# Feeding the expert layers: plain row loads with TensorE transposes in place of the DMA transpose, and the buffers, PSUM banks and semaphores that go with them

A Trainium2 kernel in raw Bass, reviewed for correctness before it was run.

## The reference

~~~python
import numpy as np
import jax
import jax.numpy as jnp
def _softmax(x, axis=-1):
    return jax.nn.softmax(x, axis=axis)
def _gelu(x):
    return jax.nn.gelu(x, approximate=True)
def _silu(x):
    return jax.nn.silu(x)
def _sigmoid(x):
    return jax.nn.sigmoid(x)
def _layernorm(x, axis=-1, eps=1e-05):
    m = jnp.mean(x, axis=axis, keepdims=True)
    v = jnp.var(x, axis=axis, keepdims=True)
    return (x - m) / jnp.sqrt(v + eps)
def _scatter_add(tgt, idx, src, axis=0):
    return tgt.at[idx].add(src)
def _segment_sum(src, seg, n):
    return jax.ops.segment_sum(src, seg, n)
kernel_name = 'mk_lm_tower_d1_tok_ids1024_r4_ae537c'
def setup_inputs(seed: int=0):
    np.random.seed(seed)
    _w = jnp.asarray
    def _rec_inputs():
        import jax
        import jax.numpy as jnp
        _rk = jax.random.key(seed)
        x = jax.random.randint(jax.random.fold_in(_rk, 1), (2, 2048), 0, 64, jnp.int32)
        return x
    x = _rec_inputs()
    def _L0_tok_setup():
        import jax, jax.numpy as jnp
        import numpy as np
        N_FFT = 64
        HOP = 64
        NUM_FREQ = N_FFT // 2 + 1
        def _stft_mag(sig, window):
            L = sig.shape[1]
            pad = N_FFT // 2
            x = jnp.pad(sig, ((0, 0), (pad, pad)), mode='reflect')
            n_frames = 1 + L // HOP
            idx = jnp.arange(n_frames)[:, None] * HOP + jnp.arange(N_FFT)[None, :]
            frames = x[:, idx] * window
            spec = jnp.fft.rfft(frames, axis=-1)
            r, im = (spec.real, spec.imag)
            m2 = r * r + im * im
            mag = jnp.where(m2 == 0, 0.0, jnp.sqrt(jnp.where(m2 == 0, 1.0, m2)))
            return (mag, n_frames)
        def _linear_interp_last(feat, out_len):
            in_len = feat.shape[-1]
            coord = jnp.clip((jnp.arange(out_len) + 0.5) * (in_len / out_len) - 0.5, 0.0, in_len - 1.0)
            i0 = jnp.floor(coord).astype(jnp.int32)
            i1 = jnp.minimum(i0 + 1, in_len - 1)
            w = (coord - i0).astype(feat.dtype)
            return feat[..., i0] * (1.0 - w) + feat[..., i1] * w
        key = jax.random.key(seed)
        k0, k1, k2 = jax.random.split(key, 3)
        B, L, V, d_model = (2, 256, 64, 256)
        d_emb = int(d_model * 0.7)
        d_stft = d_model - d_emb
        input_ids = jax.random.randint(k0, (B, L), 0, V)
        emb_table = jax.random.normal(k1, (V, d_emb), jnp.float32) * 0.02
        proj_w = jax.random.normal(k2, (d_stft, V * NUM_FREQ), jnp.float32) * 0.02
        proj_b = jnp.zeros((d_stft,), jnp.float32)
        n = jnp.arange(N_FFT, dtype=jnp.float32)
        window = 0.5 * (1.0 - jnp.cos(2.0 * jnp.pi * n / N_FFT))
        return {'input_ids': input_ids, 'emb_table': emb_table, 'proj_w': proj_w, 'proj_b': proj_b, 'window': window}
    _L0_tok_all = _L0_tok_setup()
    _L0_tok_in = {k: v for k, v in _L0_tok_all.items() if k in ('emb_table', 'proj_w', 'proj_b', 'window')}
    del _L0_tok_all
    def _L0_attn_setup():
        import jax, jax.numpy as jnp
        import numpy as np
        H = 256
        W_CTX = 2
        def _local_attention(x, Wq, bq, Wk, bk, Wv, bv):
            B, S, Hd = x.shape
            Q = x @ Wq + bq
            K = x @ Wk + bk
            V = x @ Wv + bv
            w = W_CTX
            win = 2 * w + 1
            idx = jnp.arange(S)[:, None] + jnp.arange(-w, w + 1)[None, :]
            valid = (idx >= 0) & (idx < S)
            idx_c = jnp.clip(idx, 0, S - 1)
            Kw = K[:, idx_c]
            Vw = V[:, idx_c]
            scores = jnp.einsum('bsh,bswh->bsw', Q, Kw) / jnp.sqrt(jnp.float32(Hd))
            scores = jnp.where(valid[None], scores, -jnp.inf)
            probs = jax.nn.softmax(scores, axis=-1)
            return jnp.einsum('bsw,bswh->bsh', probs, Vw)
        key = jax.random.key(seed)
        ks = jax.random.split(key, 7)
        B, S = (4, 512)
        sd = 1.0 / np.sqrt(H)
        inp = {'sequence_output': jax.random.normal(ks[0], (B, S, H), dtype=jnp.float32), 'Wq': jax.random.uniform(ks[1], (H, H), jnp.float32, -sd, sd), 'bq': jax.random.uniform(ks[2], (H,), jnp.float32, -sd, sd), 'Wk': jax.random.uniform(ks[3], (H, H), jnp.float32, -sd, sd), 'bk': jax.random.uniform(ks[4], (H,), jnp.float32, -sd, sd), 'Wv': jax.random.uniform(ks[5], (H, H), jnp.float32, -sd, sd), 'bv': jax.random.uniform(ks[6], (H,), jnp.float32, -sd, sd)}
        return inp
    _L0_attn_all = _L0_attn_setup()
    _L0_attn_in = {k: v for k, v in _L0_attn_all.items() if k in ('Wq', 'bq', 'Wk', 'bk', 'Wv', 'bv')}
    del _L0_attn_all
    def _L0_ffn_setup():
        import math
        import jax, jax.numpy as jnp
        import numpy as np
        E = 8
        K = 2
        CF = 1.25
        D = 256
        F = 512
        B, S = (4, 512)
        key = jax.random.key(seed)
        ks = jax.random.split(key, 8)
        sd = 1.0 / math.sqrt(D)
        sf = 1.0 / math.sqrt(F)
        return {'x': jax.random.normal(ks[0], (B, S, D), jnp.float32), 'router_w': jax.random.normal(ks[1], (D, E), jnp.float32) * sd, 'router_b': jnp.zeros((E,), jnp.float32), 'w1': jax.random.normal(ks[2], (E, D, F), jnp.float32) * sd, 'b1': jax.random.normal(ks[3], (E, F), jnp.float32) * 0.01, 'w2': jax.random.normal(ks[4], (E, F, D), jnp.float32) * sf, 'b2': jax.random.normal(ks[5], (E, D), jnp.float32) * 0.01}
    _L0_ffn_all = _L0_ffn_setup()
    _L0_ffn_in = {k: v for k, v in _L0_ffn_all.items() if k in ('router_w', 'router_b', 'w1', 'b1', 'w2', 'b2')}
    del _L0_ffn_all
    return {'x': x, 'L0_tok_emb_table': _L0_tok_in['emb_table'], 'L0_tok_proj_w': _L0_tok_in['proj_w'], 'L0_tok_proj_b': _L0_tok_in['proj_b'], 'L0_tok_window': _L0_tok_in['window'], 'L0_attn_Wq': _L0_attn_in['Wq'], 'L0_attn_bq': _L0_attn_in['bq'], 'L0_attn_Wk': _L0_attn_in['Wk'], 'L0_attn_bk': _L0_attn_in['bk'], 'L0_attn_Wv': _L0_attn_in['Wv'], 'L0_attn_bv': _L0_attn_in['bv'], 'L0_ffn_router_w': _L0_ffn_in['router_w'], 'L0_ffn_router_b': _L0_ffn_in['router_b'], 'L0_ffn_w1': _L0_ffn_in['w1'], 'L0_ffn_b1': _L0_ffn_in['b1'], 'L0_ffn_w2': _L0_ffn_in['w2'], 'L0_ffn_b2': _L0_ffn_in['b2']}
def reference(x, L0_tok_emb_table, L0_tok_proj_w, L0_tok_proj_b, L0_tok_window, L0_attn_Wq, L0_attn_bq, L0_attn_Wk, L0_attn_bk, L0_attn_Wv, L0_attn_bv, L0_ffn_router_w, L0_ffn_router_b, L0_ffn_w1, L0_ffn_b1, L0_ffn_w2, L0_ffn_b2):
    import jax
    import jax.numpy as jnp
    def _L0_tok_ref(input_ids, emb_table, proj_w, proj_b, window):
        import jax, jax.numpy as jnp
        import numpy as np
        N_FFT = 64
        HOP = 64
        NUM_FREQ = N_FFT // 2 + 1
        def _stft_mag(sig, window):
            L = sig.shape[1]
            pad = N_FFT // 2
            x = jnp.pad(sig, ((0, 0), (pad, pad)), mode='reflect')
            n_frames = 1 + L // HOP
            idx = jnp.arange(n_frames)[:, None] * HOP + jnp.arange(N_FFT)[None, :]
            frames = x[:, idx] * window
            spec = jnp.fft.rfft(frames, axis=-1)
            r, im = (spec.real, spec.imag)
            m2 = r * r + im * im
            mag = jnp.where(m2 == 0, 0.0, jnp.sqrt(jnp.where(m2 == 0, 1.0, m2)))
            return (mag, n_frames)
        def _linear_interp_last(feat, out_len):
            in_len = feat.shape[-1]
            coord = jnp.clip((jnp.arange(out_len) + 0.5) * (in_len / out_len) - 0.5, 0.0, in_len - 1.0)
            i0 = jnp.floor(coord).astype(jnp.int32)
            i1 = jnp.minimum(i0 + 1, in_len - 1)
            w = (coord - i0).astype(feat.dtype)
            return feat[..., i0] * (1.0 - w) + feat[..., i1] * w
        B, L = input_ids.shape
        V = emb_table.shape[0]
        word_embeds = emb_table[input_ids]
        sig = jax.nn.one_hot(input_ids, V, dtype=jnp.float32)
        sig = jnp.transpose(sig, (0, 2, 1)).reshape(B * V, L)
        mag, T = _stft_mag(sig, window)
        feat = mag.reshape(B, V, T, NUM_FREQ).transpose(0, 3, 1, 2)
        feat = feat.reshape(B, NUM_FREQ * V, T)
        up = _linear_interp_last(feat, L)
        stft_feat = jnp.transpose(up, (0, 2, 1))
        stft_enc = stft_feat @ proj_w.T + proj_b
        return jnp.concatenate([word_embeds, stft_enc], axis=-1)
    def _L0_attn_ref(sequence_output, Wq, bq, Wk, bk, Wv, bv):
        import jax, jax.numpy as jnp
        import numpy as np
        H = 256
        W_CTX = 2
        def _local_attention(x, Wq, bq, Wk, bk, Wv, bv):
            B, S, Hd = x.shape
            Q = x @ Wq + bq
            K = x @ Wk + bk
            V = x @ Wv + bv
            w = W_CTX
            win = 2 * w + 1
            idx = jnp.arange(S)[:, None] + jnp.arange(-w, w + 1)[None, :]
            valid = (idx >= 0) & (idx < S)
            idx_c = jnp.clip(idx, 0, S - 1)
            Kw = K[:, idx_c]
            Vw = V[:, idx_c]
            scores = jnp.einsum('bsh,bswh->bsw', Q, Kw) / jnp.sqrt(jnp.float32(Hd))
            scores = jnp.where(valid[None], scores, -jnp.inf)
            probs = jax.nn.softmax(scores, axis=-1)
            return jnp.einsum('bsw,bswh->bsh', probs, Vw)
        return _local_attention(sequence_output, Wq, bq, Wk, bk, Wv, bv)
    def _L0_ffn_ref(x, router_w, router_b, w1, b1, w2, b2):
        import math
        import jax, jax.numpy as jnp
        import numpy as np
        E = 8
        K = 2
        CF = 1.25
        D = 256
        F = 512
        B, S = (4, 512)
        b, s, d = x.shape
        xf = x.reshape(-1, d)
        T = b * s
        A = T * K
        cap = max(1, int(math.ceil(CF * A / E)))
        logits = xf @ router_w + router_b
        probs = jax.nn.softmax(logits, axis=-1)
        topk_p, topk_i = jax.lax.top_k(probs, K)
        topk_p = topk_p / jnp.clip(topk_p.sum(-1, keepdims=True), 1e-09)
        a_tok = jnp.repeat(jnp.arange(T), K)
        a_exp = topk_i.reshape(-1)
        a_w = topk_p.reshape(-1)
        order = jnp.argsort(a_exp)
        se, st, sw = (a_exp[order], a_tok[order], a_w[order])
        counts = jnp.bincount(se, length=E)
        starts = jnp.cumsum(counts) - counts
        rank = jnp.arange(A) - starts[se]
        keep = rank < cap
        slot = jnp.where(keep, se * cap + rank, E * cap)
        buf = jnp.zeros((E * cap + 1, d), x.dtype).at[slot].set(xf[st])
        buf = buf[:-1].reshape(E, cap, d)
        h = jax.nn.gelu(jnp.einsum('ecd,edf->ecf', buf, w1) + b1[:, None, :], approximate=False)
        eo = jnp.einsum('ecf,efd->ecd', h, w2) + b2[:, None, :]
        eo_flat = jnp.concatenate([eo.reshape(E * cap, d), jnp.zeros((1, d), x.dtype)], axis=0)
        w = jnp.where(keep, sw, 0.0)[:, None]
        out = jnp.zeros_like(xf).at[st].add(eo_flat[slot] * w)
        return out.reshape(b, s, d)
    h = _L0_tok_ref(x, L0_tok_emb_table, L0_tok_proj_w, L0_tok_proj_b, L0_tok_window)
    h = h + _L0_attn_ref(_layernorm(h, axis=-1), L0_attn_Wq, L0_attn_bq, L0_attn_Wk, L0_attn_bk, L0_attn_Wv, L0_attn_bv)
    h = h + _L0_ffn_ref(_layernorm(h, axis=-1), L0_ffn_router_w, L0_ffn_router_b, L0_ffn_w1, L0_ffn_b1, L0_ffn_w2, L0_ffn_b2)
    return h
_drawn_inputs = setup_inputs
def setup_inputs(seed=0):
    import zlib
    import numpy as np
    out = dict(_drawn_inputs(seed))
    spreads = {'L0_tok_proj_b': (0.0, 0.1), 'L0_ffn_router_b': (0.0, 0.1)}
    factors = {'L0_attn_Wq': 8.0,
     'L0_attn_bq': 38.272,
     'L0_attn_Wk': 8.0,
     'L0_attn_bk': 64.0,
     'L0_ffn_b1': 8.0,
     'L0_ffn_b2': 7.482}
    for name, (base, spread) in spreads.items():
        noise = np.random.default_rng([zlib.crc32(name.encode()), seed]).standard_normal(out[name].shape)
        drawn = base * np.exp(spread * noise) if base else spread * noise
        out[name] = jnp.asarray(drawn.astype(out[name].dtype))
    for name, factor in factors.items():
        out[name] = (out[name] * factor).astype(out[name].dtype)
    return out
~~~

## The kernel before

This version passed the check below.

Parts that the change does not touch are left out, as marked.

~~~python
from contextlib import ExitStack
import numpy as np
import concourse.bass as bass
from concourse import mybir
ALU = mybir.AluOpType
ACT = mybir.ActivationFunctionType
AX = mybir.AxisListType
F32 = mybir.dt.float32
F16 = mybir.dt.float16
BF16 = mybir.dt.bfloat16
I32 = mybir.dt.int32
P = 128
B, L = 2, 2048
TOK = B * L
V, NF, FR = 64, 33, 33
H, DE = 256, 179
DS = H - DE
NFP = 17
KZ = V + FR + 1
GRP, NG = 512, TOK // 512
NT = TOK // P
TPG = GRP // P
WCTX = 2
WIN = GRP + 2 * WCTX
KEYS = P + 2 * WCTX
EVEN = KZ - 2
HW = WIN // 2
OW = H + 8 + 1
E, FF = 8, 512
CAP = 1280
ST = CAP // P
HS = ST // 2
HALF = HS * P
CH = HALF // 2
FT = FF // P
STAGES = 10
EXTRA = 384
XB = 3
GB = 4
HALVES = 2 * E
RING = 16
ROW = H + 16
META = E + 1
FAR = 32768.0
CHUNKS = ((0, 2), (2, 2), (4, 2), (6, 1), (7, 1))
EPS = 1e-5
DFT_SCALE = 256.0
X_SCALE = 16.0
W_SCALE = 256.0
FRAMES_PER_BANK = 512 // (2 * NFP)
C_DFT = 0
C_IOTA = C_DFT + 4 * NFP
C_PART = C_IOTA + P
C_ID = C_PART + 1
C_TRI = C_ID + P
C_SUM = C_TRI + P
C_ROW97 = C_SUM + (NG // 2) ** 2
C_TOK = C_ROW97 + KZ
C_PREF = C_TOK + NT
C_BASE = C_PREF + E
C_LIM = C_BASE + E
C_DUMP = C_LIM + E
C_PAD = C_DUMP + 2 * NT
NCONST = C_PAD + ST
def wait(eng, sem, value):
    if isinstance(value, int) and value <= 0:
        return
    eng.wait_ge(sem, value)
def build(nc, ids_frames, ids_win, window, emb, proj_w, proj_b, wq, wk, wv, bqk, bv, wr, br,
          w1, b1, w2, b2, consts, frames_of, masks, out):
    with ExitStack() as ctx:
        def sb(name, shape, dt=F32):
            return ctx.enter_context(nc.sbuf_tensor(name, shape, dt))
        def sem(name):
            return ctx.enter_context(nc.semaphore(name))
        w1s = sb("w1s", [P, 2, E, 2, FF], F16)
        w2s = sb("w2s", [P, 2, E, FT, H], F16)
        b1s = sb("b1s", [P, E, FT])
        con = sb("con", [P, NCONST])
        slots = sb("slots", [P, 2, NT], I32)
        counts = sb("counts", [P, NT, E], BF16)
        before = sb("before", [P, E])
        before_b = sb("before_b", [P, E], BF16)
        base_b = sb("base_b", [P, E], BF16)
        meta = sb("meta", [P, HALVES, HS, META], I32)
        tri_b = sb("tri_b", [P, P], BF16)
        ones_b = sb("ones_b", [P, P], BF16)
        sixteen = sb("sixteen", [P, TPG])
        reg_h = sb("reg_h", [P, NT * OW])
        reg_z = sb("reg_z", [P, NG * WIN + RING * ROW])
        reg_w = sb("reg_w", [P, 2048])
        reg_a = sb("reg_a", [P, 8960])
        reg_p = sb("reg_p", [P, 2 * TPG * H])
        reg_r = sb("reg_r", [P, 896])
        def carve(region, at, parts, dims, dt=F32, first=0):
            size = {F32: 4, I32: 4, F16: 2, BF16: 2}[dt]
            n = int(np.prod(dims))
            words = (n * size + 3) // 4
            ap = region[first:first + parts, at:at + words]
            if dt != F32:
                ap = ap.bitcast(dt)
            if len(dims) > 1:
                names = [f"d{i}" for i in range(len(dims))]
                ap = ap.rearrange(f"p ({' '.join(names)}) -> p {' '.join(names)}",
                                  **{m: d for m, d in zip(names[1:], dims[1:])})
            return ap
        onehot = carve(reg_h, 0, P, [B * FR, V], F16)
        sq = carve(reg_h, 2112, P, [B * FR, 2, NFP])
        sq_floor = carve(reg_h, 2112, P, [B * FR * NFP])
        m2 = carve(reg_h, 4356, P, [B * FR, NFP])
        root = carve(reg_h, 5478, P, [B * FR, NFP])
        mag = carve(reg_h, 6600, P, [NFP, B * FR])
        pw = carve(reg_a, 0, P, [NFP, DS])
        hc = reg_h[:, :].rearrange("p (t c) -> p t c", c=OW)
        hT = carve(reg_h, 0, P, [2, 2, FT, HALF], F16)
        y = carve(reg_h, 5120, P, [2, HS, H])
        gel = carve(reg_a, 0, P, [GB, CH])
        assert 7680 <= NT * OW and 6600 + NFP * B * FR <= NT * OW
        zall = carve(reg_z, 0, KZ, [NG, WIN])
        ids = carve(reg_z, NG * WIN, V, [NG, WIN], I32)
        x2w = carve(reg_z, NG * WIN, P, [RING, ROW])
        x2i = carve(reg_z, NG * WIN, P, [RING, ROW], I32)
        x2 = carve(reg_z, NG * WIN, P, [RING, 2 * ROW], F16)
        xT = carve(reg_z, 0, P, [XB, 4, HALF], F16)
        metaf = meta[:, :, :, :].bitcast(F32)
        assert XB * 4 * HALF // 2 <= NG * WIN
        stage = [carve(reg_w, 2 * FF * n, P, [2 * FF]) if n < 2 else
                 carve(reg_h, 2 * FF * (n - 2), P, [2 * FF]) for n in range(STAGES)]
        stage += stage[:2 * E - STAGES]
        mask = carve(reg_a, 0, P, [4, TPG, KEYS])
        used = 4 * TPG * KEYS
        def work(parts, dims, dt=F32):
            nonlocal used
            ap = carve(reg_a, used, parts, dims, dt)
            used += (int(np.prod(dims)) * (2 if dt in (F16, BF16) else 4) + 3) // 4
            return ap
        u = work(KZ, [WIN])
        zq = work(KZ, [GRP])
        gT = work(KZ, [GRP])
        sm = work(P, [TPG, KEYS])
        pr = work(P, [TPG, KEYS])
        zm, zm_odd = (carve(reg_a, used - k * TPG * KEYS, KZ, [2, HW]) for k in (1, 2))
        prT = work(P, [GRP])
        prE = work(2 * WCTX, [TPG, 32])
        ut = work(P, [TPG + 1, KZ])
        yT = work(KZ, [GRP])
        inv_std = work(KZ, [2, WIN])
        sd = work(NG // 2, [2, HW])
        rinv = work(NG // 2, [2, HW])
# ... lines 150 to 154 left out
        warm = work(P, [2])
        assert used <= 8960
        qT, kT, tvT = (carve(reg_a, 4 * TPG * KEYS + k, P, [2, B, KZ]) for k in (
            WIN + GRP, WIN, WIN + 2 * GRP + 2 * TPG * KEYS))
        cut = 0
        def route(dims, dt=F32):
# ... lines 161 to 169 left out
        newly = route([E])
        assert cut <= 896
        stats = sb("stats", [P, NT, 6])
        gap, var2, half_v, seed = (sb(n, [P, NT]) for n in ("gap", "var2", "half_v", "seed"))
# ... lines 174 to 188 left out
        wd_hi = carve(reg_h, 7856, P, [2, 2 * NFP], F16)
        wd16 = carve(reg_h, 7890, P, [2, 2 * NFP], F16)
        bv_s = carve(reg_h, 8192, 1, [H])
        pbs = carve(reg_h, 8192, P, [DS])
# ... lines 193 to 196 left out
        bank = [ctx.enter_context(nc.psum_tensor(f"bank{i}", [P, 512], F32)) for i in range(8)]
        bank_s = [bank[0], bank[1]]
        ranks = bank[5][:, 0:8 * E]
        slot_rows = nc.dram_tensor("slot_rows", [E * CAP + 2 * TOK, ROW], F32, kind="Internal").ap()
        slot_x = slot_rows.bitcast(F16)
        inv_dram = nc.dram_tensor("inv_rows", [NG, WIN], F32, kind="Internal").ap()
        ld_con_first = sem("ld_con_first")
# ... lines 204 to 216 left out
            "v_done", "v_chain", "tb_centred", "b_done", "b_ready"))
        tvT_done, tvT_ready, lr_done, tabs_ready = (sem(n) for n in (
            "tvT_done", "tvT_ready", "lr_done", "tabs_ready"))
        z_ready, mz_done, zm_ready, zm_used, sd_ready, rinv_ready, inv_landed, one_landed = (sem(n) for n in (
            "z_ready", "mz_done", "zm_ready", "zm_used", "sd_ready", "rinv_ready", "inv_landed", "one_landed"))
        u_ready, g_done, g_ready, s_done, masked, max_ready, nmax_ready = (sem(n) for n in (
            "u_ready", "g_done", "g_ready", "s_done", "masked", "max_ready", "nmax_ready"))
        exp_done, rec_ready, probs_ready, ut_done, ut_ready, pt_done = (sem(n) for n in (
            "exp_done", "rec_ready", "probs_ready", "ut_done", "ut_ready", "pt_done"))
        prT_ready, mix_done, mix_ready, zq_ready, o_done, hc_ready = (sem(n) for n in (
            "prT_ready", "mix_done", "mix_ready", "zq_ready", "o_done", "hc_ready"))
        stats_ready = sem("stats_ready")
        hout_ready, scaled, pair_hi, stage_free = (sem(n) for n in (
            "hout_ready", "scaled", "pair_hi", "stage_free"))
        var_chain, r_ready, x_hi, x_lo, rows_sent, fill_ready, filled = (sem(n) for n in (
            "var_chain", "r_ready", "x_hi", "x_lo", "rows_sent", "fill_ready", "filled"))
        rt_chain, logits_ready, exps_ready, counts_ready, ranks_done, ranks_read, slots_ready = (sem(n) for n in (
            "rt_chain", "logits_ready", "exps_ready", "counts_ready", "ranks_done", "ranks_read", "slots_ready"))
        l1_done, gelu_done, hi_ready, lo_ready = (sem(n) for n in (
            "l1_done", "gelu_done", "hi_ready", "lo_ready"))
        y_done, y_scaled, y_ready, b2_ready, misc_ready = (sem(n) for n in (
            "y_done", "y_scaled", "y_ready", "b2_ready", "misc_ready"))
        sent_low = [sem(f"sent_low{c}") for c in range(len(CHUNKS))]
        sent_high = [sem(f"sent_high{c}") for c in range(len(CHUNKS))]
        landed = [sem(f"landed{j}") for j in range(XB)]
        hout_sent = [sem(f"hout_sent{j}") for j in range(2)]
        scattered = [sem(f"scattered{j}") for j in range(2)]
        iota_f = con[:, C_IOTA:C_IOTA + P]
        part_f = con[:, C_PART:C_PART + 1]
        ident = con[:, C_ID:C_ID + P]
        def chunk_tiles(c):
            first, n = CHUNKS[c]
            return range(TPG * first, TPG * (first + n))
        def ended(g):
            return [c for c, (first, n) in enumerate(CHUNKS) if first + n - 1 == g]
        def chunk_of(n):
            return next(c for c in range(len(CHUNKS)) if n in chunk_tiles(c))
        w1_v = w1.rearrange("e (k p) f -> p e k f", p=P)
# ... lines 255 to 263 left out
        def _(sp):
# ... lines 265 to 297 left out
            def spread_inverse(g):
                wait(sp, u_ready, 2 * (g - 1))
                wait(sp, inv_landed, 32 * g)
                src = inv_dram[g:g + 1, :]
                sp.dma_start(inv_std[0:EVEN, g % 2, :], src.partition_broadcast(EVEN)).then_inc(inv_landed, 16)
# ... lines 303 to 308 left out
            spread_inverse(0)
            spread_inverse(1)
            send_inverse(1)
            spread_inverse(2)
            spread_inverse(3)
            for g in range(NG):
                if 4 <= g + 3 < NG:
                    spread_inverse(g + 3)
                send_residual(g)
            for j in range(2):
                sp.wait_ge(hout_sent[j], 8 * NG)
            sp.dma_start(b2s, b2.partition_broadcast(P)).then_inc(ld_b2, 16)
            for c in range(len(CHUNKS)):
                sp.wait_ge(sent_low[c], 16 * len(chunk_tiles(c)))
            for k in range(HALVES):
                if k == 2:
                    for c in range(len(CHUNKS)):
                        sp.wait_ge(sent_high[c], 16 * len(chunk_tiles(c)))
                wait(sp, l1_done, 8 * (k - XB + 1))
                sp.dma_start_transpose(out=xT[:, k % XB, :, :],
                                       in_=slot_x[k * HALF:(k + 1) * HALF, 0:2 * H]).then_inc(landed[k % XB], 16)
                sp.dma_start(meta[:, k, :, :],
                             slot_rows.bitcast(I32)[k * HALF:(k + 1) * HALF, H:H + META].rearrange(
                                 "(s p) c -> p s c", p=P)).then_inc(landed[k % XB], 16)
        @block.gpsimd
        def _(pool):
            nc.gpsimd.memset(ta[:, :, :], 0.0).then_inc(t_zero, 1)
            nc.gpsimd.memset(tb[:, :, :], 0.0).then_inc(t_zero, 1)
            nc.gpsimd.memset(sixteen[:, :], X_SCALE).then_inc(t_zero, 1)
            def pair_low(n):
                dst = (w1s, w2s)[n % 2]
                pool.wait_ge(pair_hi, n + 1)
                nc.gpsimd.tensor_tensor(dst[:, 1, n // 2, :, :].rearrange("p k c -> p (k c)"), stage[n],
                                        dst[:, 0, n // 2, :, :].rearrange("p k c -> p (k c)"),
                                        ALU.subtract).then_inc(stage_free, 1)
            for n in range(2 * E):
                pair_low(n)
            pool.wait_ge(filled, 16 * (E + 1))
            def send_rows(c, side, tiles=None):
                pool.wait_ge(slots_ready, c + 1)
                for n in tiles or chunk_tiles(c):
                    pool.wait_ge(x_lo, n + 1)
                    nc.gpsimd.indirect_dma_start(
                        out=slot_rows,
                        out_offset=bass.IndirectOffsetOnAxis(ap=slots[:, side, n:n + 1], axis=0),
                        in_=x2w[:, n % RING, :], in_offset=None).then_inc((sent_low, sent_high)[side][c], 16)
            for c in (0, 1):
                send_rows(c, 0)
# ... lines 357 to 363 left out
            for j in range(2):
                pool.wait_ge(hout_sent[j], 8 * NG)
            for k in range(HALVES):
                pool.wait_ge(landed[k % XB], 32 * (k // XB + 1))
                for j in range(2):
                    wait(pool, scattered[j], 80 * (k // 2))
                for s in range(HS):
                    pool.wait_ge(y_ready, HS * k + s + 1)
                    nc.gpsimd.indirect_dma_start(
                        out=out.rearrange("t p c -> (t p) c"),
# ... lines 374 to 378 left out
        def _(act):
            act.wait_ge(t_zero, 3)
            nc.scalar.activation(warm[:, 0:1], sixteen[:, 0:1], ACT.Sqrt)
            def pair_high(n):
                act.wait_ge(ld_stage[n % STAGES], 16 * (n // STAGES + 1))
                nc.scalar.activation(stage[n], stage[n], ACT.Copy, scale=W_SCALE).then_inc(scaled, 1)
                act.wait_ge(scaled, n + 1)
                nc.scalar.activation((w1s, w2s)[n % 2][:, 0, n // 2, :, :].rearrange("p k c -> p (k c)"), stage[n],
                                     ACT.Copy).then_inc(pair_hi, 1)
            for c, (first, n) in enumerate(chunks):
                act.wait_ge(dft_done, c + 1)
# ... lines 390 to 397 left out
            nc.scalar.activation(mall[:, :, :].rearrange("p b k -> p (b k)"), bank[5][0:KZ, 0:B * KZ],
                                 ACT.Copy).then_inc(m_ready, 1)
            pair_high(2)
            act.wait_ge(q_done, 1)
            nc.scalar.activation(qT[:, :, :, :].rearrange("p j b k -> p (j b k)"), bank[6][:, 0:2 * B * KZ],
                                 ACT.Copy).then_inc(qk_copied, 1)
            act.wait_ge(k_done, 1)
            nc.scalar.activation(kT[:, :, :, :].rearrange("p j b k -> p (j b k)"), bank[7][:, 0:2 * B * KZ],
                                 ACT.Copy).then_inc(qk_copied, 1)
            pair_high(3)
            pair_high(4)
            act.wait_ge(b_done, 1)
            nc.scalar.activation(ball[:, :, :].rearrange("p b k -> p (b k)"), bank[4][0:KZ, 0:B * KZ],
                                 ACT.Copy, scale=H ** -0.5).then_inc(b_ready, 1)
            for half in range(2):
                for n in (range(5, 8), range(8, 12))[half]:
                    pair_high(n)
                act.wait_ge(zm_used, NG // 2 * (half + 1))
                wait(act, rinv_ready, half)
                for hf in range(2):
                    nc.scalar.activation(sd[:, hf, :], bank[2 + hf][0:NG // 2, 0:HW], ACT.Sqrt, scale=1.0 / H,
# ... lines 419 to 425 left out
            def copy_g(g):
                act.wait_ge(g_done, g + 1)
                wait(act, s_done, g)
                nc.scalar.activation(gT, bank[4][0:KZ, :], ACT.Copy).then_inc(g_ready, 1)
            def copy_ut(g):
                act.wait_ge(ut_done, g + 1)
                wait(act, mix_done, g)
                nc.scalar.activation(ut[:, 0:TPG, :].rearrange("p t k -> p (t k)"), bank[5][:, 0:TPG * KZ],
                                     ACT.Copy).then_inc(ut_ready, 1)
                nc.scalar.activation(ut[0:2 * WCTX, TPG, :], bank[5][0:2 * WCTX, TPG * KZ:(TPG + 1) * KZ],
                                     ACT.Copy).then_inc(ut_ready, 1)
            def exps(g, t):
                if t == 0:
                    act.wait_ge(nmax_ready, g + 1)
                    wait(act, pt_done, g)
                nc.scalar.activation(pr[:, t, :], sm[:, t, :], ACT.Exp, bias=nmx[:, t:t + 1],
                                     accum_out=psum_row[:, t:t + 1]).then_inc(exp_done, 1)
            def copy_prT(g):
                act.wait_ge(pt_done, g + 1)
                wait(act, mix_done, g)
                nc.scalar.activation(prT, bank[3][:, :], ACT.Copy).then_inc(prT_ready, 1)
                nc.scalar.activation(prE.rearrange("p t q -> p (t q)"), bank[7][0:2 * WCTX, EXTRA:EXTRA + TPG * 32],
                                     ACT.Copy).then_inc(prT_ready, 1)
            def rows_high(c, tiles):
                act.wait_ge(r_ready, c + 1)
# ... lines 451 to 458 left out
            def residual_rows(g):
                wait(act, hout_sent[g % 2], 16 * (g // 2))
                for t in range(TPG):
                    n = TPG * g + t
# ... lines 463 to 469 left out
            def attend(g):
                more, more2 = g + 1 < NG, g + 2 < NG
                act.wait_ge(mix_done, g + 1)
                wait(act, o_done, TPG * g)
                nc.scalar.activation(yT, bank[2][0:KZ, :], ACT.Copy).then_inc(mix_ready, 1)
                if more:
                    copy_ut(g + 1)
# ... lines 477 to 480 left out
                for t, then_exps in enumerate(((0, 1), (2, 3), (), ())):
                    n = TPG * g + t
                    act.wait_ge(o_done, n + 1)
                    nc.scalar.activation(hc[:, n, :], bank[6 + t % 2][:, 0:OW], ACT.Copy).then_inc(hc_ready, 1)
                    if more:
                        for to in then_exps:
# ... lines 487 to 496 left out
                    tiles = chunk_tiles(c)
                    rows_high(c, tiles if len(tiles) == TPG else tiles[:6])
                residual_rows(g)
            copy_g(0)
            pair_high(12)
            copy_ut(0)
            for t in range(TPG):
                exps(0, t)
            pair_high(13)
            copy_prT(0)
            copy_g(1)
            pair_high(14)
            pair_high(15)
            for g in range(NG):
                attend(g)
            last = len(CHUNKS) - 1
            route_exps(last)
            rows_high(last, chunk_tiles(last))
            def gelus(k):
                e = k // 2
                for f in range(FT):
                    for c in range(2):
                        n = 8 * k + 2 * f + c
                        act.wait_ge(l1_done, n + 1)
                        wait(act, lo_ready, n - GB + 1)
                        nc.scalar.activation(gel[:, n % GB, :], bank[n % 4][:, 0:CH], ACT.Gelu,
                                             bias=b1s[:, e, f:f + 1],
                                             scale=1.0 / (X_SCALE * W_SCALE)).then_inc(gelu_done, 1)
            def weighted(k):
                e = k // 2
                act.wait_ge(landed[k % XB], 32 * (k // XB + 1))
                wait(act, scattered[k % 2], 80 * e)
                for s in range(HS):
                    n = HS * k + s
                    act.wait_ge(y_done, n + 1)
                    nc.scalar.activation(y[:, k % 2, s, :], bank[4 + n % 4][:, 0:H], ACT.Copy,
                                         scale=metaf[:, k, s, 1 + e:2 + e]).then_inc(y_scaled, 1)
            act.wait_ge(ld_bias, 16)
            gelus(0)
            for k in range(1, HALVES - 1):
                gelus(k)
                weighted(k - 1)
            weighted(HALVES - 2)
            gelus(HALVES - 1)
            weighted(HALVES - 1)
        @block.vector
        def _(dve):
            chain = {}
            def then(ins, s):
                chain[id(s)] = chain.get(id(s), 0) + 1
                ins.then_inc(s, 1)
                dve.wait_ge(s, chain[id(s)])
            dve.wait_ge(ld_con_first, 16)
            dve.wait_ge(ld_ids, 32)
            wdf = wd.rearrange("p a b -> p (a b)")
            then(nc.vector.tensor_scalar(wdf, con[:, C_DFT:C_DFT + 4 * NFP], win_s[:, 0:1], DFT_SCALE,
                                         ALU.mult, ALU.mult), wd_chain)
            then(nc.vector.tensor_copy(wd_hi.rearrange("p a b -> p (a b)"), wdf), wd_chain)
            nc.vector.tensor_copy(wd16[0:V, :, :], wd_hi[0:V, :, :]).then_inc(wd_ready, 1)
            nc.vector.tensor_tensor(wd16[V:P, :, :], wd[V:P, :, :], wd_hi[V:P, :, :],
                                    ALU.subtract).then_inc(wd_ready, 1)
            for first, n in chunks:
                nc.vector.tensor_tensor(
                    onehot[:, first:first + n, :],
                    ids_f[:, first:first + n].unsqueeze(2).to_broadcast([P, n, V]),
                    con[:, C_IOTA:C_IOTA + V].unsqueeze(1).to_broadcast([P, n, V]),
                    ALU.is_equal).then_inc(oh_ready, 1)
            dve.wait_ge(ld_win, 16)
            dve.wait_ge(ld_con, 16)
            nc.vector.tensor_scalar(zall[0:V, :, :].rearrange("p g w -> p (g w)"),
                                    ids.rearrange("p g w -> p (g w)"), part_f[0:V, :], None,
                                    ALU.is_equal).then_inc(z_ready, 1)
            nc.vector.memset(epsr[:, :], EPS).then_inc(misc_ready, 1)
            nc.vector.tensor_copy(tri_b[:, :], con[:, C_TRI:C_TRI + P]).then_inc(misc_ready, 1)
            nc.vector.memset(ones_b[:, :], 1.0).then_inc(misc_ready, 1)
            nc.vector.tensor_copy(base_b[:, :], con[:, C_BASE:C_BASE + E]).then_inc(misc_ready, 1)
            nc.vector.memset(before[:, :], 0.0).then_inc(misc_ready, 1)
            dve.wait_ge(z_ready, 1)
            nc.vector.memset(x2w, 0.0).then_inc(fill_ready, 1)
            dve.wait_ge(fill_ready, 1)
            nc.vector.tensor_copy(x2i[:, 0:ST, H], con[:, C_PAD:C_PAD + ST]).then_inc(fill_ready, 1)
            dve.wait_ge(sq_done, len(chunks))
            nc.vector.tensor_tensor(m2, sq[:, :, 0, :], sq[:, :, 1, :], ALU.add).then_inc(m2_done, 1)
            dve.wait_ge(m2_done, 1)
            nc.vector.tensor_scalar(sq_floor, m2.rearrange("p f j -> p (f j)"), 1e-30, None,
                                    ALU.max).then_inc(m2_done, 1)
            dve.wait_ge(root_done, 1)
            nc.vector.scalar_tensor_tensor(mag.rearrange("p j f -> p f j"), m2, 0.0, root, ALU.is_gt,
                                           ALU.mult).then_inc(mag_done, 1)
            dve.wait_ge(ld_pw, 32)
            dve.wait_ge(ld_emb, 32)
            dve.wait_ge(t_zero, 3)
            dve.wait_ge(enc_done, 1)
            then(nc.vector.tensor_tensor(ta[V:V + FR, :, DE:H],
                                         bank[1][V:V + FR, 0:B * DS].rearrange("p (b d) -> p b d", b=B),
                                         pbs[V:V + FR, :].unsqueeze(1).to_broadcast([FR, B, DS]),
# ... lines 593 to 619 left out
            def invert(half):
                dve.wait_ge(sd_ready, 2 * (half + 1))
                wait(dve, rows_sent, 16 * half)
                nc.vector.reciprocal(rinv.rearrange("p h w -> p (h w)"),
                                     sd.rearrange("p h w -> p (h w)")).then_inc(rinv_ready, 1)
# ... lines 625 to 635 left out
            def normed(g):
                dve.wait_ge(b_ready, 1)
                wait(dve, ut_done, g)
                nc.vector.tensor_copy(bcur, ball[:, g // (NG // B), :]).then_inc(u_ready, 1)
                dve.wait_ge(one_landed, 16)
                dve.wait_ge(inv_landed, 32 * (g + 1))
                nc.vector.tensor_tensor(u, zall[:, g, :], inv_std[:, g % 2, :], ALU.mult).then_inc(u_ready, 1)
            def scores(g):
                dve.wait_ge(s_done, g + 1)
                wait(dve, exp_done, TPG * g)
                m = mask[:, g % 4, :, :]
                for hf in range(2):
# ... lines 648 to 660 left out
            def queries(g):
                wait(dve, o_done, TPG * g)
                nc.vector.tensor_copy(zq, zall[:, g, WCTX:WCTX + GRP]).then_inc(zq_ready, 1)
            def spreads(g):
# ... lines 665 to 844 left out
            def pairs(k):
                if k == 0:
                    dve.wait_ge(sent_high[last], 16 * len(chunk_tiles(last)))
                wait(dve, y_done, HS * (k - 1))
                for f in range(FT):
                    for c in range(2):
                        n = 8 * k + 2 * f + c
                        dve.wait_ge(gelu_done, n + 1)
                        cols = slice(c * CH, (c + 1) * CH)
                        ts(hT[:, k % 2, 0, f, cols], gel[:, n % GB, :], X_SCALE, None, ALU.mult).then_inc(hi_ready, 1)
                        dve.wait_ge(hi_ready, n + 1)
                        stt(hT[:, k % 2, 1, f, cols], gel[:, n % GB, :], X_SCALE, hT[:, k % 2, 0, f, cols],
                            ALU.mult, ALU.subtract).then_inc(lo_ready, 1)
            def biased(k):
                e = k // 2
                for s in range(HS):
                    dve.wait_ge(y_scaled, HS * k + s + 1)
                    stt(y[:, k % 2, s, :], b2s[:, e, :], metaf[:, k, s, 1 + e:2 + e], y[:, k % 2, s, :],
                        ALU.mult, ALU.add).then_inc(y_ready, 1)
# ... lines 864 to 872 left out
        def _(pe):
# ... lines 874 to 965 left out
            def table_times_u(g):
                pe.wait_ge(u_ready, 2 * (g + 1))
                wait(pe, g_ready, g)
                mm(bank[4][0:KZ, :], bcur, u[:, WCTX:WCTX + GRP], start=True, stop=True).then_inc(g_done, 1)
            def scores(g):
                pe.wait_ge(g_ready, g + 1)
                wait(pe, masked, 2 * g)
                for t in range(TPG):
                    last = mm(bank_s[t // 2][:, (t % 2) * KEYS:(t % 2 + 1) * KEYS], gT[:, t * P:(t + 1) * P],
                              u[:, t * P:t * P + KEYS], start=True, stop=True)
                last.then_inc(s_done, 1)
                wait(pe, ut_ready, 2 * g)
                for t in range(TPG):
                    nc.tensor.transpose(bank[5][:, t * KZ:(t + 1) * KZ], u[:, t * P:(t + 1) * P],
                                        ident[0:KZ, 0:KZ])
                nc.tensor.transpose(bank[5][0:2 * WCTX, TPG * KZ:(TPG + 1) * KZ], u[:, GRP:WIN],
                                    ident[0:KZ, 0:KZ]).then_inc(ut_done, 1)
            def turn_probs(g):
                pe.wait_ge(probs_ready, g + 1)
                if g == 0:
                    pe.wait_ge(tabs_ready, 2)
                wait(pe, prT_ready, 2 * g)
                wait(pe, hc_ready, TPG * g)
                for t in range(TPG):
                    nc.tensor.transpose(bank[3][:, t * P:(t + 1) * P], pr[:, t, 0:P], ident)
# ... lines 991 to 993 left out
            def mix(g):
                pe.wait_ge(prT_ready, 2 * (g + 1))
                pe.wait_ge(ut_ready, 2 * (g + 1))
                wait(pe, mix_ready, g)
                for t in range(TPG):
                    mm(bank[2][0:KZ, t * P:(t + 1) * P], ut[:, t, :], prT[:, t * P:(t + 1) * P],
# ... lines 1000 to 1003 left out
            def residual(g):
# ... lines 1005 to 1007 left out
                for t in range(TPG):
                    wait(pe, hc_ready, TPG * g + t - 1)
                    mm(bank[6 + t % 2][:, 0:OW], zq[:, t * P:(t + 1) * P], ta_b, start=True, stop=False)
                    mm(bank[6 + t % 2][:, 0:OW], yT[:, t * P:(t + 1) * P], tb_b, start=False,
                       stop=True).then_inc(o_done, 1)
            def rank(c):
# ... lines 1014 to 1016 left out
                pe.wait_ge(counts_ready, c + 1)
                pe.wait_ge(misc_ready, 5)
                pe.wait_ge(ut_ready, 2 * min(first + groups + 2, NG))
                cells = counts[:, tiles[0]:tiles[-1] + 1, :]
                mm(ranks[:, 0:n * E], tri_b[:, :], cells.rearrange("p t e -> p (t e)"), start=True, stop=False)
                if c:
                    mm(ranks[:, 0:n * E].rearrange("p (t e) -> p t e", e=E), ones_b[:, :],
                       before_b[:, :].unsqueeze(1).to_broadcast([P, n, E]), start=False, stop=False)
                for t in range(n - 1):
                    mm(ranks[:, (t + 1) * E:n * E].rearrange("p (t e) -> p t e", e=E), ones_b[:, :],
                       cells[:, t:t + 1, :].to_broadcast([P, n - 1 - t, E]), start=False, stop=False)
                mm(ranks[:, 0:n * E].rearrange("p (t e) -> p t e", e=E), ones_b[0:1, :],
                   base_b[0:1, :].unsqueeze(1).to_broadcast([1, n, E]), start=False, stop=True).then_inc(ranks_done, 1)
            def attend(g):
                more, more2 = g + 1 < NG, g + 2 < NG
                mix(g)
                if more:
                    for c in ended(g - 2):
                        pe.wait_ge(ranks_read, c + 1)
                    scores(g + 1)
                residual(g)
                if more:
                    turn_probs(g + 1)
                if more2:
                    table_times_u(g + 2)
                for c in ended(g - 1):
                    rank(c)
            table_times_u(0)
            scores(0)
            turn_probs(0)
            table_times_u(1)
            for g in range(NG):
                attend(g)
            rank(len(CHUNKS) - 1)
            def layer1(k):
                e = k // 2
                pe.wait_ge(landed[k % XB], 32 * (k // XB + 1))
                for f in range(FT):
                    for c in range(2):
                        n = 8 * k + 2 * f + c
                        wait(pe, gelu_done, n - 3)
                        for kt in range(2):
                            for wp, xp in ((0, 0), (0, 1), (1, 0)):
                                last = mm(bank[n % 4][:, 0:CH], w1s[:, wp, e, kt, f * P:(f + 1) * P],
                                          xT[:, k % XB, 2 * xp + kt, c * CH:(c + 1) * CH],
                                          start=(kt == 0 and wp == 0 and xp == 0), stop=(kt == 1 and wp == 1))
                        last.then_inc(l1_done, 1)
            def layer2(k):
                e = k // 2
                pe.wait_ge(lo_ready, 8 * (k + 1))
                for s in range(HS):
                    n = HS * k + s
                    wait(pe, y_scaled, n - 3)
                    for f in range(FT):
                        for hp, wp in ((0, 0), (0, 1), (1, 0)):
                            last = mm(bank[4 + n % 4][:, 0:H], hT[:, k % 2, hp, f, s * P:(s + 1) * P],
                                      w2s[:, wp, e, f, :],
                                      start=(f == 0 and hp == 0 and wp == 0), stop=(f == FT - 1 and hp == 1))
                    last.then_inc(y_done, 1)
            pe.wait_ge(stage_free, 2 * E)
            layer1(0)
            for k in range(1, HALVES - 1):
                layer1(k)
                layer2(k - 1)
            layer2(HALVES - 2)
            layer1(HALVES - 1)
            layer2(HALVES - 1)
def constants():
    con = np.zeros((P, NCONST), np.float32)
    n = np.arange(V)
    dft = np.zeros((V, 2, 2, NFP), np.float64)
    for par in range(2):
        for j in range(NFP):
            f = 2 * j + par
            if f < NF:
                turn = (f * n) % V
                dft[:, par, 0, j] = np.cos(2 * np.pi * turn / V)
                dft[:, par, 1, j] = np.where(turn % (V // 2) == 0, 0.0, -np.sin(2 * np.pi * turn / V))
                dft[:, par, 0, j] = np.where(turn % (V // 2) == V // 4, 0.0, dft[:, par, 0, j])
    con[:, C_DFT:C_DFT + 4 * NFP] = np.tile(dft.reshape(V, -1), (2, 1))
# ... lines 1097 to 1116 left out
    np.add.at(z, (i1, t), w)
    frames_of = np.zeros((FR + 1, NG, WIN), np.float32)
    frames_of[FR] = 1.0
    masks = np.full((P, NG // B, TPG, KEYS), -1e30, np.float32)
# ... lines 1121 to 1132 left out
def kernel(**inputs):
# ... lines 1134 to 1139 left out
    ids_frames = np.ascontiguousarray(
        np.tile(np.stack([padded[:, f * V:f * V + V] for f in range(FR)], 1).reshape(B * FR, V).T, (2, 1)))
# ... lines 1142 to 1149 left out
    arrays = {
        "ids_frames": ids_frames, "ids_win": ids_win, "window": np.tile(a["L0_tok_window"].reshape(V, 1), (2, 1)),
# ... lines 1152 to 1158 left out
    aps = [nc.dram_tensor(name, v.shape, mybir.dt.from_np(v.dtype), kind="ExternalInput").ap()
           for name, v in arrays.items()]
    out = nc.dram_tensor("out", (NT + ST, P, H), F32, kind="ExternalOutput").ap()
# ... lines 1162 to 1165 left out
~~~

## The change

The expert stage used to fetch each half expert's token rows with a transposing DMA straight into `xT`. Now SP loads the rows untransposed into a three-deep buffer `xg`. TensorE turns each 128-row tile with four fp16 transposes into banks 0 and 1, and ScalarE copies the result into a two-deep `xT`. The transposes for half `k + 2` are interleaved with the second layer of half `k`, and layer 1 moves to banks 2 and 3 to make room.

~~~diff
--- before.py
+++ after.py
@@ -82,8 +82,9 @@
         before = sb("before", [P, E])
         before_b = sb("before_b", [P, E], BF16)
         base_b = sb("base_b", [P, E], BF16)
         meta = sb("meta", [P, HALVES, HS, META], I32)
+        ident16 = sb("ident16", [P, P], F16)
         tri_b = sb("tri_b", [P, P], BF16)
         ones_b = sb("ones_b", [P, P], BF16)
         sixteen = sb("sixteen", [P, TPG])
         reg_h = sb("reg_h", [P, NT * OW])
@@ -120,11 +121,12 @@
         ids = carve(reg_z, NG * WIN, V, [NG, WIN], I32)
         x2w = carve(reg_z, NG * WIN, P, [RING, ROW])
         x2i = carve(reg_z, NG * WIN, P, [RING, ROW], I32)
         x2 = carve(reg_z, NG * WIN, P, [RING, 2 * ROW], F16)
-        xT = carve(reg_z, 0, P, [XB, 4, HALF], F16)
+        xT = carve(reg_z, 0, P, [2, 4, HALF], F16)
+        xg = carve(reg_z, NG * WIN, P, [XB, HS, 2 * H], F16)
         metaf = meta[:, :, :, :].bitcast(F32)
-        assert XB * 4 * HALF // 2 <= NG * WIN
+        assert 2 * 4 * HALF // 2 <= NG * WIN and XB * HS * H <= RING * ROW
         stage = [carve(reg_w, 2 * FF * n, P, [2 * FF]) if n < 2 else
                  carve(reg_h, 2 * FF * (n - 2), P, [2 * FF]) for n in range(STAGES)]
         stage += stage[:2 * E - STAGES]
         mask = carve(reg_a, 0, P, [4, TPG, KEYS])
@@ -231,10 +233,10 @@
         var_chain, r_ready, x_hi, x_lo, rows_sent, fill_ready, filled = (sem(n) for n in (
             "var_chain", "r_ready", "x_hi", "x_lo", "rows_sent", "fill_ready", "filled"))
         rt_chain, logits_ready, exps_ready, counts_ready, ranks_done, ranks_read, slots_ready = (sem(n) for n in (
             "rt_chain", "logits_ready", "exps_ready", "counts_ready", "ranks_done", "ranks_read", "slots_ready"))
-        l1_done, gelu_done, hi_ready, lo_ready = (sem(n) for n in (
-            "l1_done", "gelu_done", "hi_ready", "lo_ready"))
+        xt_done, xt_ready, l1_done, gelu_done, hi_ready, lo_ready = (sem(n) for n in (
+            "xt_done", "xt_ready", "l1_done", "gelu_done", "hi_ready", "lo_ready"))
         y_done, y_scaled, y_ready, b2_ready, misc_ready = (sem(n) for n in (
             "y_done", "y_scaled", "y_ready", "b2_ready", "misc_ready"))
         sent_low = [sem(f"sent_low{c}") for c in range(len(CHUNKS))]
         sent_high = [sem(f"sent_high{c}") for c in range(len(CHUNKS))]
@@ -323,11 +325,11 @@
             for k in range(HALVES):
                 if k == 2:
                     for c in range(len(CHUNKS)):
                         sp.wait_ge(sent_high[c], 16 * len(chunk_tiles(c)))
-                wait(sp, l1_done, 8 * (k - XB + 1))
-                sp.dma_start_transpose(out=xT[:, k % XB, :, :],
-                                       in_=slot_x[k * HALF:(k + 1) * HALF, 0:2 * H]).then_inc(landed[k % XB], 16)
+                wait(sp, xt_done, HS * (k - XB + 1))
+                sp.dma_start(xg[:, k % XB, :, :], slot_x[k * HALF:(k + 1) * HALF, 0:2 * H].rearrange(
+                    "(s p) c -> p s c", p=P)).then_inc(landed[k % XB], 16)
                 sp.dma_start(meta[:, k, :, :],
                              slot_rows.bitcast(I32)[k * HALF:(k + 1) * HALF, H:H + META].rearrange(
                                  "(s p) c -> p s c", p=P)).then_inc(landed[k % XB], 16)
         @block.gpsimd
@@ -511,29 +513,42 @@
                 attend(g)
             last = len(CHUNKS) - 1
             route_exps(last)
             rows_high(last, chunk_tiles(last))
+            def rows_T(k, s):
+                n = HS * k + s
+                act.wait_ge(xt_done, n + 1)
+                if s == 0:
+                    wait(act, l1_done, 8 * (k - 1))
+                tx = bank[n % 2][:, 0:256].bitcast(F16).rearrange("p (c n) -> p c n", c=4)
+                nc.scalar.activation(xT[:, k % 2, :, s * P:(s + 1) * P], tx, ACT.Copy).then_inc(xt_ready, 1)
             def gelus(k):
                 e = k // 2
                 for f in range(FT):
                     for c in range(2):
                         n = 8 * k + 2 * f + c
                         act.wait_ge(l1_done, n + 1)
                         wait(act, lo_ready, n - GB + 1)
-                        nc.scalar.activation(gel[:, n % GB, :], bank[n % 4][:, 0:CH], ACT.Gelu,
+                        nc.scalar.activation(gel[:, n % GB, :], bank[2 + n % 2][:, 0:CH], ACT.Gelu,
                                              bias=b1s[:, e, f:f + 1],
                                              scale=1.0 / (X_SCALE * W_SCALE)).then_inc(gelu_done, 1)
             def weighted(k):
                 e = k // 2
                 act.wait_ge(landed[k % XB], 32 * (k // XB + 1))
                 wait(act, scattered[k % 2], 80 * e)
                 for s in range(HS):
                     n = HS * k + s
+                    if k + 2 < HALVES:
+                        rows_T(k + 2, s)
                     act.wait_ge(y_done, n + 1)
                     nc.scalar.activation(y[:, k % 2, s, :], bank[4 + n % 4][:, 0:H], ACT.Copy,
                                          scale=metaf[:, k, s, 1 + e:2 + e]).then_inc(y_scaled, 1)
             act.wait_ge(ld_bias, 16)
+            for s in range(HS):
+                rows_T(0, s)
             gelus(0)
+            for s in range(HS):
+                rows_T(1, s)
             for k in range(1, HALVES - 1):
                 gelus(k)
                 weighted(k - 1)
             weighted(HALVES - 2)
@@ -570,8 +585,9 @@
             nc.vector.tensor_copy(tri_b[:, :], con[:, C_TRI:C_TRI + P]).then_inc(misc_ready, 1)
             nc.vector.memset(ones_b[:, :], 1.0).then_inc(misc_ready, 1)
             nc.vector.tensor_copy(base_b[:, :], con[:, C_BASE:C_BASE + E]).then_inc(misc_ready, 1)
             nc.vector.memset(before[:, :], 0.0).then_inc(misc_ready, 1)
+            nc.vector.tensor_copy(ident16[:, :], ident).then_inc(misc_ready, 1)
             dve.wait_ge(z_ready, 1)
             nc.vector.memset(x2w, 0.0).then_inc(fill_ready, 1)
             dve.wait_ge(fill_ready, 1)
             nc.vector.tensor_copy(x2i[:, 0:ST, H], con[:, C_PAD:C_PAD + ST]).then_inc(fill_ready, 1)
@@ -1047,35 +1063,51 @@
             table_times_u(1)
             for g in range(NG):
                 attend(g)
             rank(len(CHUNKS) - 1)
+            def rows_T(k, s):
+                n = HS * k + s
+                pe.wait_ge(landed[k % XB], 32 * (k // XB + 1))
+                wait(pe, xt_ready, n - 1)
+                tx = bank[n % 2][:, 0:256].bitcast(F16)
+                for c in range(4):
+                    last = nc.tensor.transpose(tx[:, c * P:(c + 1) * P], xg[:, k % XB, s, c * P:(c + 1) * P],
+                                               ident16[:, :])
+                last.then_inc(xt_done, 1)
             def layer1(k):
                 e = k // 2
-                pe.wait_ge(landed[k % XB], 32 * (k // XB + 1))
+                pe.wait_ge(xt_ready, HS * (k + 1))
                 for f in range(FT):
                     for c in range(2):
                         n = 8 * k + 2 * f + c
-                        wait(pe, gelu_done, n - 3)
+                        wait(pe, gelu_done, n - 1)
                         for kt in range(2):
                             for wp, xp in ((0, 0), (0, 1), (1, 0)):
-                                last = mm(bank[n % 4][:, 0:CH], w1s[:, wp, e, kt, f * P:(f + 1) * P],
-                                          xT[:, k % XB, 2 * xp + kt, c * CH:(c + 1) * CH],
+                                last = mm(bank[2 + n % 2][:, 0:CH], w1s[:, wp, e, kt, f * P:(f + 1) * P],
+                                          xT[:, k % 2, 2 * xp + kt, c * CH:(c + 1) * CH],
                                           start=(kt == 0 and wp == 0 and xp == 0), stop=(kt == 1 and wp == 1))
                         last.then_inc(l1_done, 1)
             def layer2(k):
                 e = k // 2
                 pe.wait_ge(lo_ready, 8 * (k + 1))
                 for s in range(HS):
                     n = HS * k + s
+                    if k + 2 < HALVES:
+                        rows_T(k + 2, s)
                     wait(pe, y_scaled, n - 3)
                     for f in range(FT):
                         for hp, wp in ((0, 0), (0, 1), (1, 0)):
                             last = mm(bank[4 + n % 4][:, 0:H], hT[:, k % 2, hp, f, s * P:(s + 1) * P],
                                       w2s[:, wp, e, f, :],
                                       start=(f == 0 and hp == 0 and wp == 0), stop=(f == FT - 1 and hp == 1))
                     last.then_inc(y_done, 1)
             pe.wait_ge(stage_free, 2 * E)
+            pe.wait_ge(misc_ready, 6)
+            for s in range(HS):
+                rows_T(0, s)
             layer1(0)
+            for s in range(HS):
+                rows_T(1, s)
             for k in range(1, HALVES - 1):
                 layer1(k)
                 layer2(k - 1)
             layer2(HALVES - 2)
~~~

## The check

The check is the build for the chip, then a run in the instruction-level simulator with its race detector on. The run must end, and the outputs must be finite and agree with the reference within bounds. The ways it can end:

A. it passes
B. a data race: two accesses to the same memory (SBUF, PSUM or DRAM) that nothing orders, a PSUM bank conflict among them
C. a semaphore race: a wait that different increments can meet, or an increment or clear that is not ordered with a wait and can change what the wait sees
D. deadlock or hang: instructions wait on each other for ever, whether the build finds the cycle, the simulator stops, or the run times out
E. NaN or inf turns up in an output or on the way
F. wrong values: finite, but they differ from the reference by more than the check allows
G. a read of memory that was never written or still holds another tile's data, or an access out of bounds
H. the build refuses the kernel: no space, an operand or instruction that the hardware rules do not allow, or a check of the builder such as low-precision accumulation
I. the chip stops the program with an error

## The review, before the run

**xg over the x2w ring (least trusted).** `xg = carve(reg_z, NG * WIN, ...)` starts at the same word as `x2w`. The old `xT` lay at word 0, over `zall` only.
- `x2w` is the source of the scatters, `in_=x2w[:, n % RING, :]`. Each tile is sent twice, for side 0 (`sent_low`) and side 1 (`sent_high`).
- Before half 0 SP waits for every `sent_low`. The wait for `sent_high` stands under `if k == 2:`. That was sound for the DRAM rows if expert 0's rows come only from side 0, as this split implies. It was also sound for SBUF, because the old destination missed the ring.
- One `xg` buffer is 5·512 fp16 = 1280 words and a ring slot is 272 words. `xg[:, 0]` covers slots 0–4 and `xg[:, 1]` covers slots 4–9.
- With `CHUNKS`, the last owners of slots 0–7 are tiles 16–23 (chunk 2), and of slots 8–9 tiles 24–25 (chunk 3). Their side-1 scatters read exactly these bytes.
- At k = 0 and 1, `wait(sp, xt_done, HS * (k - XB + 1))` has a value ≤ 0 and is skipped. The `hout_sent` waits concern other buffers. DVE's wait on `sent_high[last]` in `pairs(0)` does not hold SP.
- Pool's exact send order is in omitted lines. Even if chunk 2's and 3's high sends are issued before the last low send, SP never waits on their semaphores. The Trainium skill's "DMA: Bandwidth & Descriptors" says DMAs sharing a queue or engine are not ordered by that; only the full completion count is. So nothing shown orders the `xg` write after the `x2w` read.
- `xg[:, 2]` is loaded after the k == 2 wait and is safe.

**xg reuse.** Half k needs `xt_done` ≥ 5(k−2), which is all five tiles of half k−3. Safe.

**landed.** Two DMAs add 32 per half. The next pair on that semaphore follows PE's own wait for the full count, through `xt_done`. `meta` has its own slot per half. Safe.

**Banks 0/1.** Tile n waits `xt_ready` ≥ n−1, so the copy of tile n−2 is finished. The earlier scores were read before `probs_ready`, which PE awaited in `turn_probs(7)`. Safe.

**Banks 2/3.** `wait(pe, gelu_done, n - 1)` covers the gelu of n−2. The first uses follow PE's waits on `mix_ready` and `prT_ready`, as before. Layer 2 keeps banks 4–7. Safe.

**xT reuse.** ACT waits `l1_done` ≥ 8(k−1), which is layer 1 of half k−2. PE waits `xt_ready` ≥ 5(k+1). Two buffers take 2560 words of 4128. Safe.

**Deadlock.** PE and ACT use the same order: T(0), layer1/gelu(0), T(1), then T(k+2, s) just before y(k, s).
- In T(1), tile 7 needs `xt_ready` 6, which comes after `gelus(0)`; that needs only `l1_done` 8 and DVE's `pairs(0)`.
- Half 15 is turned during layer 2 of half 13, before `layer1(15)`. Totals are 80 `xt_done` and 80 `xt_ready`. No cycle found.

**misc_ready.** Six increments now come from DVE in order. `rank` still needs the first five, and PE waits for 6 before using `ident16`. `ident` is read after `ld_con`.

**Layout.** Row s·128+p goes to partition p. Column block c = 2·xp+kt matches the high and low halves, and the destination columns `s * P:(s + 1) * P` match the row order.

**Operand rules.** Input, identity and PSUM view are all fp16. Each block has 128 elements and starts at a multiple of 256 bytes. The skill's "PSUM — Partial Sum Buffer" allows several transposes packed in one bank, since none accumulates. The new SBUF tensor costs 256 bytes per partition.

**Values.** fp16 through a transpose and a Copy should be exact. Unused slot rows appear to be zero-filled before the sends.

Chances: A 13%, B 77%, C 2%, D 2%, E 1%, F 2%, G 1%, H 2%, I 0%.

Forecast: B

## The result

The version failed with a data race.

~~~text
RaceCondition: Single-core race (core 0)
WRITE(reg_z) without proper synchronization with prior op READ(reg_z) that updates sent_high3 to 16, but this WRITE only waited on sent_high3 >= 0. Both are SDMA packets (numbered per (queue, engine) ring, over the whole run, in the order their producers registered them): prior is packets on SWDGE queue 0 (qPoolDynamic) engines 0,1,2,3,4,5,6,7,8,9,10,11,12,13,14,15 (#56 on engine 0); current is packets on HWDGE queue of SP (qSPDynamicHW) engines 0,1,2,3,4,5,6,7,8,9,10,11,12,13,14,15 (#66 on engine 0): different DMA queues, and nothing but a waited semaphore orders packets across queues. Remedy [cut]
Prior Instruction I-480 :  PL DMACopy out=[dt.float32@slot_rows_set:[[272, 18432], [1, 272]]] in=[dt.float32@reg_z_set+6304:[[8480, 128], [1, 272]], dt.int32@slots_set+56:[[64, 128], [1, 1]], R[Pool_last_index_478]] queue=qPoolDynamic mode=Copy oob_is_err=True cce_op=AluOpType.bypass single_packet=False ant_dge_precooked=False  update:S[sent_high3]+=16
Current Instruction I-158 :  SP DMACopy out=[dt.float16@reg_z_set+10816:[[16960, 128], [512, 5], [1, 512]]] in=[dt.float16@slot_rows_set+348160:[[544, 128], [69632, 5], [1, 512]]] queue=qSPDynamicHW mode=Copy oob_is_err=True cce_op=AluOpType.bypass single_packet=False ant_dge_precooked=True  update:S[landed1]+=16
~~~

## The repair

A later version passed the same check. Against the failing version:

~~~diff
--- before.py
+++ after.py
@@ -117,21 +117,21 @@
         y = carve(reg_h, 5120, P, [2, HS, H])
         gel = carve(reg_a, 0, P, [GB, CH])
         assert 7680 <= NT * OW and 6600 + NFP * B * FR <= NT * OW
         zall = carve(reg_z, 0, KZ, [NG, WIN])
         ids = carve(reg_z, NG * WIN, V, [NG, WIN], I32)
         x2w = carve(reg_z, NG * WIN, P, [RING, ROW])
         x2i = carve(reg_z, NG * WIN, P, [RING, ROW], I32)
         x2 = carve(reg_z, NG * WIN, P, [RING, 2 * ROW], F16)
         xT = carve(reg_z, 0, P, [2, 4, HALF], F16)
-        xg = carve(reg_z, NG * WIN, P, [XB, HS, 2 * H], F16)
+        xg = carve(reg_a, GB * CH, P, [XB, HS, 2 * H], F16)
         metaf = meta[:, :, :, :].bitcast(F32)
-        assert 2 * 4 * HALF // 2 <= NG * WIN and XB * HS * H <= RING * ROW
+        assert 2 * 4 * HALF // 2 <= NG * WIN and GB * CH + XB * HS * H <= 8960
         stage = [carve(reg_w, 2 * FF * n, P, [2 * FF]) if n < 2 else
                  carve(reg_h, 2 * FF * (n - 2), P, [2 * FF]) for n in range(STAGES)]
         stage += stage[:2 * E - STAGES]
         mask = carve(reg_a, 0, P, [4, TPG, KEYS])
         used = 4 * TPG * KEYS
         def work(parts, dims, dt=F32):
             nonlocal used
             ap = carve(reg_a, used, parts, dims, dt)
             used += (int(np.prod(dims)) * (2 if dt in (F16, BF16) else 4) + 3) // 4
~~~

## Why

**The fault.** The change places the new load buffer on top of the rows that the scatters still read:

`xg = carve(reg_z, NG * WIN, P, [XB, HS, 2 * H], F16)`

`x2w` starts at the same word, `NG * WIN` = 8·516 = 4128. The ring takes 16·272 = 4352 words, so a partition of `reg_z` is 8480 words long, which is the step in the tool's read pattern.

Decoding the two accesses in the message:

- **Prior read.** It starts at word 6304, and 6304 − 4128 = 2176 = 8·272, so it reads ring slot 8. Its index column is `slots` word 56 = 32 + 24, which is side 1 of tile 24. Tile 24 is the first tile of chunk 3 (group 6, tiles 24–27). This agrees with `sent_high3` being raised to 16, its first increment.
- **Current write.** It starts at fp16 element 10816, which is word 5408 = 4128 + 1280, so it fills `xg[:, 1]`. The DRAM source offset is 348160 / 544 = row 640 = `HALF`, so k = 1, and it updates `landed1`.

One `xg` buffer is 5·256 = 1280 words. The write therefore covers words 5408–6687, and slot 8 (6304–6575) lies wholly inside it.

Before that write SP has waited for every `sent_low` and for `hout_sent`. Its waits on `sent_high` stand under `if k == 2:`, one trip later. The reuse wait `wait(sp, xt_done, HS * (k - XB + 1))` is for 5·(1 − 2) = −5 at k = 1, and the helper skips it. So no wait shown makes SP observe `sent_high3`, and the tool says "only waited on sent_high3 >= 0".

The `k == 2` wait was enough before the change, when the DMA wrote `xT` at word 0. Three buffers took 3840 of the 4128 words ahead of the ring. The late wait then had only the DRAM rows to protect; after the change it also had to protect the scatter's SBUF source, and it comes too late for that.

**The repair.** One line removes the race:

`xg = carve(reg_a, GB * CH, P, [XB, HS, 2 * H], F16)`

The load now writes a different SBUF tensor from the one the scatter reads, so the two share no bytes. This is a cure and does not merely quiet the checker. The `k == 2` wait goes back to protecting the DRAM rows alone, and the first two halves still need not wait for the high-side sends. The assert in the diff only follows the move: 4·320 + 3·5·256 = 5120 words, within 8960.

The new place was attention scratch: parts of the masks, `u`, `zq`, `gT`, `sm`, `pr` and the start of `prT`. SP's existing `sent_low` waits include the last chunk, whose rows are computed after group 7's attention. `gel` keeps words 0–1279, below the new buffer. The repaired version passed the check, so the race detector reported no race among these accesses.

Moving the `sent_high` waits before k = 0 would also order the pair (not run). It could hold back the first loads.

**Not settled.** `xg[:, 0]` covers slots 0–4, whose last owners are tiles 16–20 of chunk 2, and SP has no shown wait on `sent_high2` at k = 0 either. The message names only the pair at k = 1. Whether the earlier pair also raced, or was ordered through lines left out, is not shown.

## On a chip

It could do harm if Pool issues the side-1 scatter of tile 24 after the low-side sends that SP waits for, since then no wait shown covers its read. The Trainium skill's "DMA: Bandwidth & Descriptors" says that within one queue of one engine, when a later descriptor completes, an earlier one has finished reading, though perhaps not writing. A high-side send issued before the last low-side one might therefore be covered; Pool's order lies in lines left out. If the load lands first, the side-1 scatter of tile 24 sends out overwritten bytes, including the trailing metadata of the row, and high-side experts get wrong rows. How often the timing would allow this is not shown (not run).

## The review in hindsight

The review had the cause and the letter. The deciding step was comparing carve offsets across names: `xg` "starts at the same word as `x2w`", followed by the slot arithmetic that put tiles 24–25 under `xg[:, 1]`. It then went through SP's waits, finding the `xt_done` wait skipped at k = 0 and 1 and the `sent_high` waits one trip too late. The message shows exactly that pair, tile 24's side-1 read against the k = 1 load.

It also explained why the same `k == 2` wait had been sound while the DMA destination lay over `zall`. The chunk 2 conflict at k = 0, which it named alongside, is neither confirmed nor refuted by the report. It said openly that Pool's send order lay in omitted lines. Its remark that this order did not matter was too broad for a read: by the same page, the completion of a later send on the same queue and engine shows that an earlier one there has finished reading.

## What to carry to other kernels

When a change moves a DMA destination to another part of a shared region, list every view carved over those words and find the last reader of each, DMA sources included. A wait that was late but sufficient for the old destination may guard only the DRAM side. Evaluate reuse waits at the first trips, where a value of zero or less means no wait at all. DMAs on different queues have no order of their own: they are ordered if the waits that the later one's issuer has passed, direct or by way of another engine, lead back to the full completion count of the earlier one or of a later DMA on the earlier one's queue and engines.
